# A change to a kernel

A Trainium2 kernel in raw Bass. Each change is traced through the code before it is run; then its result is given, and at the end why.

## The inputs

The reference program's inputs, by name, type and shape:

~~~text
x: float32 [3125, 256]
src: int32 [100000]
dst: int32 [100000]
node_type_24: int32 [3125]
L0_gnn_emb: float32 [24, 256]
L0_gnn_le_W1: float32 [1024, 512]
L0_gnn_le_b1: float32 [1024]
L0_gnn_ln_g: float32 [1024]
L0_gnn_ln_b: float32 [1024]
L0_gnn_le_W2: float32 [256, 1024]
L0_gnn_le_b2: float32 [256]
L0_gnn_W1: float32 [256, 256]
L0_gnn_al1: float32 [4, 64]
L0_gnn_ar1: float32 [4, 64]
L0_gnn_b1: float32 [256]
L0_gnn_W2: float32 [256, 256]
L0_gnn_al2: float32 [4, 64]
L0_gnn_ar2: float32 [4, 64]
L0_gnn_b2: float32 [256]
L0_ffn_gate_w: float32 [256, 8]
L0_ffn_gate_b: float32 [8]
L0_ffn_w1: float32 [8, 256, 1024]
L0_ffn_b1: float32 [8, 1024]
L0_ffn_w2: float32 [8, 1024, 256]
L0_ffn_b2: float32 [8, 256]
L1_gnn_W_w: float32 [256, 256]
L1_gnn_W_b: float32 [256]
L1_gnn_U_w: float32 [256, 256]
L1_gnn_U_b: float32 [256]
L1_gnn_V_w: float32 [256, 256]
L1_gnn_V_b: float32 [256]
L1_gnn_attn_l: float32 [256]
L1_gnn_attn_r: float32 [256]
L1_gnn_gamma: float32 [256]
L1_gnn_beta: float32 [256]
L1_ffn_W1: float32 [256, 1024]
L1_ffn_b1: float32 [1024]
L1_ffn_Wg: float32 [1024, 8]
L1_ffn_bg: float32 [8]
L1_ffn_Wd: float32 [8, 1024, 256]
L1_ffn_bd: float32 [8, 256]
~~~

## The kernel

This version passes the check below. Parts that the changes do not touch are left out, as marked.

~~~python
from contextlib import ExitStack
import numpy as np
import concourse.bass as bass
from concourse import mybir
F32 = mybir.dt.float32
BF16 = mybir.dt.bfloat16
I32 = mybir.dt.int32
U32 = mybir.dt.uint32
ALU = mybir.AluOpType
ACT = mybir.ActivationFunctionType
AX = mybir.AxisListType
ds = bass.ds
P = 128
N = 3125
D = 256
NB = -(-N // P)
NP = NB * P
TAIL = N - (NB - 1) * P
E = 100000
EC = -(-E // P)
ET = 4
EG = ET * P
NG = (E + NB * (EG - 1)) // EG
UN = 4
NG = -(-NG // UN) * UN
GC = -(-NG // P)
H = 4
HD = D // H
HW = HD + 1
NC = 24
F = 1024
FC = F // P
KC = D // P
NE = 8
CAP = max(1, -(-5 * N // (4 * NE)))
# ... lines 36 to 50 left out
CW = 20
NL = 4
CK = NB * CW
SPAN = [(0, 8), (2, 12), (6, 16), (8, 20)]
FULL = ET - 1
# ... lines 56 to 59 left out
DC = 512
MT = P // H
NQ = -(-HW // MT)
NDC = -(-N // DC)
# ... lines 64 to 67 left out
QC = QR + QM
# ... lines 69 to 72 left out
QP = 32
# ... lines 74 to 76 left out
def skewed(eng, count, unroll, front, back, peel=0):
# ... lines 78 to 109 left out
    def sb(name, shape, dt=F32):
        return ctx.enter_context(nc.sbuf_tensor(stage + name, shape, dt))
# ... lines 112 to 120 left out
    def sem(name):
        sems.append(nc.alloc_semaphore(stage + name))
        return sems[-1]
# ... lines 124 to 129 left out
def ln_finish(nc, v, mv, st, rstd, s_st, s_var, s_std, eps, base=0):
# ... lines 131 to 143 left out
        self.nc, self.C, self.A, self.p = nc, C, A, p
# ... lines 145 to 222 left out
        to = below[:, b:b + 1] if b else below[:, NB:NB + 1]
# ... lines 224 to 231 left out
        sb, ps, sem = alloc(nc, ctx, "sort_")
# ... lines 233 to 238 left out
        to = [sb(f"to{k}", [P, 1], I32) for k in range(2)]
# ... lines 240 to 325 left out
def stage_encode_count(nc, C, A):
    with ExitStack() as ctx:
        sb, ps, sem = alloc(nc, ctx, "encode_")
        w1 = sb("w1", [P, KC, F]); w21 = sb("w21", [P, FC, D + 2 * H]); b21 = sb("b21", [P, D + 2 * H]); lab_w = sb("lab_w", [ST, F], BF16)
        gcol = sb("gcol", [P, FC]); bcol = sb("bcol", [P, FC]); iotaS = sb("iotaS", [P, ST])
        mv = sb("mv", [P, NB * 2]); rstd = sb("rstd", [P, NB])
        d0i = sb("d0i", [1, CG], I32); keyT = sb("keyT", [P, 2, ET * CP]); lowT = sb("lowT", [P, 2, ET * CP]); ramp16 = sb("ramp16", [P, CK], U16)
        s_w = sem("s_w")
# ... lines 334 to 354 left out
            s_v = sem("s_v"); s_key = sem("s_key"); s_low = sem("s_low"); s_d0 = sem("s_d0"); s_d0T = sem("s_d0T"); s_turn = sem("s_turn"); s_tab = sem("s_tab")
            s_st = sem("s_st"); s_var = sem("s_var"); s_std = sem("s_std"); s_bad = sem("s_bad"); s_sum = sem("s_sum"); s_lim = sem("s_lim")
            s_stk = sem("s_stk"); s_emb = sem("s_emb"); s_hi = sem("s_hi"); s_rest = sem("s_rest"); s_lw = sem("s_lw")
            s_wa = sem("s_wa"); s_wac = sem("s_wac"); s_b2 = sem("s_b2"); s_p = sem("s_p"); s_pc = sem("s_pc")
# ... lines 359 to 578 left out
        sb, ps, sem = alloc(nc, ctx, "mix_")
        one = sb("one", [P, 1])
        xn = [sb(f"xn{k}", [P, D]) for k in range(2)]
        oh = [sb(f"ohl{k}", [P, ST]) for k in range(2)]
        xT = [sb(f"xT{k}", [P, KC * P]) for k in range(2)]
# ... lines 584 to 589 left out
        p_c = [ps(f"p_c{k}", [P, 512]) for k in range(2)]
# ... lines 591 to 598 left out
        def own(g, j):
            lo, hi = SPAN[j]
# ... lines 601 to 606 left out
        def to_count(g, j):
            lo, hi = (0, CW) if j == FULL else SPAN[j]
# ... lines 609 to 611 left out
        with nc.Block(no_gpsimd_drain=True) as block:
# ... lines 613 to 629 left out
            def _(v):
# ... lines 631 to 648 left out
                def moments(b):
                    for c in range(2):
                        v.wait_ge(s_u, b * 2 + c + 1)
                        nc.vector.bn_stats(st2[:, c, :], p_u[:, c, :]).then_inc(s_bn, 1)
                    v.wait_ge(s_bn, b * 3 + 2)
                    if b >= 1:
                        v.wait_ge(s_z, b * 2)
                    nc.vector.bn_aggr(mv2[:, :], st2[:, :, :].rearrange("p a s -> p (a s)")).then_inc(s_bn, 1)
                    v.wait_ge(s_bn, b * 3 + 3)
                    nc.vector.tensor_scalar(sd2[:, :], mv2[:, 1:2], 1e-5, None, ALU.add).then_inc(s_var2, 1)
                def inverse(b):
                    v.wait_ge(s_sd, b + 1)
                    nc.vector.reciprocal(rs2[:, :], sd2[:, :]).then_inc(s_rs, 1)
                    v.wait_ge(s_rs, b + 1)
                    nc.vector.scalar_tensor_tensor(out=off2[:, :], in0=mv2[:, 0:1], scalar=-1.0, in1=rs2[:, :], op0=ALU.mult, op1=ALU.mult).then_inc(s_off2, 1)
# ... lines 664 to 829 left out
def stage_scores(nc, C, layer):
    with ExitStack() as ctx:
        sb, ps, sem = alloc(nc, ctx, f"scores{layer}_")
# ... lines 833 to 835 left out
        p_t = ps("p_t", [P, 512]); p_b = ps("p_b", [P, 512]); p_r = ps("p_r", [P, 512])
        s_v = sem("s_v"); s_t = sem("s_t"); s_bc = sem("s_bc"); s_y = sem("s_y"); s_dd = sem("s_dd"); s_e = sem("s_e"); s_rise = sem("s_rise")
# ... lines 838 to 840 left out
        with nc.Block(no_gpsimd_drain=True) as block:
            @block.sync
            def _(sp):
# ... lines 844 to 848 left out
                for c in range(2):
                    rows = C.rise_d[c * DC // P * H:(c + 1) * DC // P * H, :]
# ... lines 851 to 884 left out
            def _(act):
# ... lines 886 to 888 left out
                nc.scalar.activation(feat[:, :, HD], dd[:, :, :].rearrange("p b h -> p (b h)"), ACT.Exp).then_inc(s_e, 1)
                nc.scalar.activation(C.steep[:, :], dd[:, :, :].rearrange("p b h -> p (b h)"), ACT.Exp, scale=SLOPE - 1.0).then_inc(s_e, 1)
                act.wait_ge(s_rT, 1)
                nc.scalar.copy(riseT[:, :], p_r[0:NB * H, 0:P]).then_inc(s_rc, 1)
            @block.tensor
            def _(pe):
                pe.wait_ge(s_v, 5)
                nc.tensor.transpose(p_t[0:2 * H, 0:P], ext[:, :], C.ident[:, :]).then_inc(s_t, 1)
                pe.wait_ge(s_v, 7)
# ... lines 898 to 904 stand in the diff
        W = [sb(f"W{k}", [P, H, DC]) for k in range(3)]
        part = sb("part", [P, NQ, DC])
# ... lines 907 to 912 stand in the diff
        def blocks(c):
            return -(-width(c) // P)
# ... lines 915 to 920 stand in the diff
                        rows = C.rise_d[c * (DC // P) * H:(c * (DC // P) + blocks(c)) * H, :]
                        sp.dma_start(B[c % 2][:, 0:blocks(c), :, :].rearrange("p b h d -> p (b h d)"),
                                     rows.rearrange("r d -> (r d)").partition_broadcast(P)).then_inc(s_B[c % 2], 16)
# ... lines 924 to 929 stand in the diff
                        if c >= 2:
                            v.wait_ge(s_B[c % 2], 16 * (c // 2))
                        for q in range(NB):
# ... lines 933 to 938 stand in the diff
                                    count = C.cnt[:, q, c * DC:c * DC + n]
                                else:
                                    out, rise = W[t % 3][:, h, 0:n].rearrange("p (b d) -> p b d", d=P), B[c % 2][:, 0:blocks(c), h, :]
                                    count = C.cnt[:, q, c * DC:c * DC + n].rearrange("p (b d) -> p b d", d=P)
                                o = nc.vector.scalar_tensor_tensor(out=out, in0=rise, scalar=C.steep[:, q * H + h:q * H + h + 1], in1=count,
                                                                   op0=ALU.max, op1=ALU.mult)
# ... lines 945 to 950 stand in the diff
                    def take(c):
                        n = width(c)
                        act.wait_ge(s_mm, (c + 1) * NB)
                        if c > 0:
                            act.wait_ge(s_r, c * (DC // P))
                        for a in range(NQ):
                            nc.scalar.copy(part[:, a, 0:n], p_o[c % 2][:, a, 0:n]).then_inc(s_part, 1)
                    def keep(c):
                        for b in range(blocks(c)):
                            u = c * (DC // P) + b
                            rows = min(P, width(c) - b * P)
# ... lines 962 to 964 left out
                            to = C.acc[0:rows, u * H * HW:(u + 1) * H * HW].rearrange("p (h d) -> p h d", h=H)
# ... lines 966 to 974 stand in the diff
                    def turn(c, b):
                        u = c * (DC // P) + b
                        rows = min(P, width(c) - b * P)
                        if b == 0:
                            pe.wait_ge(s_part, (c + 1) * NQ)
                        if u >= 2:
                            pe.wait_ge(s_acc, (u - 1) * NQ)
                        for a in range(NQ):
                            t = nc.tensor.transpose(p_r[u % 2][0:rows, a, :], part[:, a, b * P:b * P + rows], C.ident[:, :])
                        t.then_inc(s_r, 1)
                    for c in range(NDC):
                        n = width(c)
                        for q in range(NB):
# ... lines 988 to 990 left out
                            for a in range(NQ):
                                lo = min(a * MT, HW - MT)
# ... lines 993 to 1002 left out
def stage_attend(nc, C, A, table, layer):
    with ExitStack() as ctx:
        sb, ps, sem = alloc(nc, ctx, f"attend{layer}_")
# ... lines 1006 to 1015 left out
        e1 = sb("e1", [P, NB * H]); mn = sb("mn", [P, NB * H]); dm = sb("dm", [P, H])
        resc = [sb(f"resc{k}", [P, H]) for k in range(2)]
        sc = sb("sc", [P, ET, H]); sl = sb("sl", [P, ET, H])
# ... lines 1019 to 1025 stand in the diff
        s_red = sem("s_red"); s_m = sem("s_m"); s_em = sem("s_em"); s_dm = sem("s_dm"); s_rc = sem("s_rc")
        s_ex = sem("s_ex"); s_sc = sem("s_sc"); s_sl = sem("s_sl"); s_p = sem("s_p"); s_pm = sem("s_pm"); s_gw = sem("s_gw")
        s_sg = sem("s_sg"); s_acc = sem("s_acc")
        HD4 = H * HW
        tables = Tables(nc, C, A, sb, sem, p_oT, [t.rearrange("p c h d -> p (c h d)") for t in (Gw[0][:, :, :, :], Gw[1][:, :, :, :])] + [G[0][:, :, :].rearrange("p c d -> p (c d)")])
        em3 = C.em[:, :].rearrange("p (b t) -> p b t", t=2 * H)
        with nc.Block(no_gpsimd_drain=True) as block:
            @block.sync
            def _(sp):
                with when_near(C, sp, 0):
                    tables.sync(sp)
                    def load(g, k, i):
                        off = sp.value_load(C.gofs[0:1, ds(g, 1)], min_val=0, max_val=E)
# ... lines 1039 to 1062 left out
            def _(v):
                with when_near(C, v, 0):
# ... lines 1065 to 1069 left out
                    e13 = e1[:, :].rearrange("p (b h) -> p b h", h=H)
# ... lines 1071 to 1141 left out
                    with v.Fori(1, NG // UN - 1) as i:
                        for k in range(UN):
                            step(i * UN + k, k)
# ... lines 1145 to 1150 stand in the diff
                    def front(g, k):
                        act.wait_ge(s_T, g + 1)
                        nc.scalar.copy(ohT[k % 2][:, :], p_oT[:, :]).then_inc(s_cp, 1)
                        nc.scalar.copy(elT[k % 2][:, :], p_eT[0:H, :]).then_inc(s_cp, 1)
                        nc.scalar.activation(pen[k % 2][:, :], p_oT[:, :], ACT.Copy, bias=-1.0).then_inc(s_cp, 1)
# ... lines 1156 to 1171 left out
            def _(pe):
                with when_near(C, pe, 0):
# ... lines 1174 to 1215 left out
                    with pe.Fori(0, NG // UN - 1) as i:
                        for k in range(UN):
                            step(i * UN + k, k)
                    for g in range(NG - UN, NG):
                        step(g, g % UN, last=g == NG - 1)
def stage_between(nc, C, A):
# ... lines 1222 to 1233 stand in the diff
        with nc.Block(no_gpsimd_drain=True) as block:
            @block.sync
            def _(sp):
# ... lines 1237 to 1274 stand in the diff
                        act.wait_ge(s_f, b - 1)
                    for c in range(KC):
                        nc.scalar.activation(hT[b % 2][:, c * P:c * P + P], p_t[b % 2][:, c * P:c * P + P], ACT.Relu, bias=cols[:, c:c + 1]).then_inc(s_tc, 1)
# ... lines 1278 to 1291 stand in the diff
                for b in range(NB):
                    pe.wait_ge(s_tc, (b + 1) * KC)
# ... lines 1294 to 1298 left out
                    if b + 2 < NB:
                        turn(b + 2)
# ... lines 1301 to 1307 stand in the diff
        xa = sb("xa", [P, NB, D])
        xT = [sb(f"xTr{k}", [P, KC * P]) for k in range(2)]
        lg = sb("lg", [P, NB, NE]); top = sb("top", [P, NB]); cand = sb("cand", [P, NB, NE]); ahead = sb("ahead", [P, NE])
        ixf = sb("ixf", [P, NB]); ex = sb("ex", [P, NB, NE]); sm = sb("sm", [P, NB])
        one = sb("one", [P, NB, NE]); up = sb("up", [P, P]); onesq = sb("onesq2", [P, P])
        tot = sb("tot", [P, NB, NE]); run = sb("run", [P, NE, NB]); pos3 = sb("pos3", [P, NB, NE]); pos = sb("pos", [P, NB])
        drop = sb("drop", [P, NB]); base = sb("base", [P, NB])
# ... lines 1315 to 1329 stand in the diff
                full = E // EC
                rows = A["dst"][0:full * EC].rearrange("(p c) -> p c", c=EC)
                sp.dma_start(C.edst[0:full // 16 * 16, :], rows[0:full // 16 * 16, :]).then_inc(s_next, 16)
                sp.dma_start(C.edst[full // 16 * 16:full, :], rows[full // 16 * 16:full, :]).then_inc(s_next, 16)
                sp.dma_start(C.edst[full:full + 1, 0:E - full * EC], A["dst"][full * EC:E].rearrange("(p c) -> p c", p=1)).then_inc(s_next, 16)
                for e in range(2):
                    sp.dma_start(C.ew1[e][:, :, :], A["ew1"][e * D:(e + 1) * D, :].rearrange("(c p) f -> p c f", p=P)).then_inc(s_next, 16)
# ... lines 1337 to 1346 left out
            def _(gp):
                nc.gpsimd.memset(C.edst[:, :], -1).then_inc(s_fill, 1)
                nc.gpsimd.memset(up[:, :], 1.0).then_inc(s_pl, 1)
                nc.gpsimd.iota(vali[:, :], pattern=[[P, NB]], base=0, channel_multiplier=1).then_inc(s_pl, 1)
                gp.wait_ge(s_pl, 2)
                nc.gpsimd.affine_select(out=up[:, :], in_=up[:, :], compare_op=ALU.is_gt, fill=0.0, base=0,
                                        pattern=[[1, P]], channel_multiplier=-1).then_inc(s_pl, 1)
                for k in range(2):
                    nc.gpsimd.memset(C.exi[k][:, :, :], 0.0).then_inc(s_fill, 1)
                gp.wait_ge(s_fill, 3)
# ... lines 1357 to 1381 stand in the diff
                    nc.vector.scalar_tensor_tensor(out=x, in0=t1[b % 2][:, :], scalar=0.0, in1=x, op0=ALU.max, op1=ALU.add).then_inc(s_e3, 1)
                def stats(b):
                    v.wait_ge(s_e3, b + 1)
                    nc.vector.bn_stats(st[:, b * 6:b * 6 + 6], C.X[:, b * D:(b + 1) * D]).then_inc(s_st, 1)
                def moments(b):
                    v.wait_ge(s_st, b + 1)
                    nc.vector.bn_aggr(mv[:, b * 2:b * 2 + 2], st[:, b * 6:b * 6 + 6]).then_inc(s_mv, 1)
                def variance(b):
                    v.wait_ge(s_mv, b + 1)
                    nc.vector.tensor_scalar(rstd[:, b:b + 1], mv[:, b * 2 + 1:b * 2 + 2], 1e-5, None, ALU.add).then_inc(s_var, 1)
# ... lines 1392 to 1417 stand in the diff
                v.wait_ge(s_lc, 1)
                nc.vector.tensor_reduce(top[:, :], lg[:, :, :], AX.X, ALU.max).then_inc(s_top, 1)
                nc.vector.tensor_scalar(ahead[:, :], C.iota[:, 0:NE], float(-NE), None, ALU.add).then_inc(s_top, 1)
                v.wait_ge(s_top, 2)
                nc.vector.tensor_tensor(ex[:, :, :], lg[:, :, :], top[:, :].unsqueeze(2).broadcast_to([P, NB, NE]), ALU.subtract).then_inc(s_ex0, 1)
                nc.vector.tensor_tensor(cand[:, :, :], lg[:, :, :], top[:, :].unsqueeze(2).broadcast_to([P, NB, NE]), ALU.is_equal).then_inc(s_top, 1)
                v.wait_ge(s_top, 3)
                nc.vector.tensor_tensor(cand[:, :, :], cand[:, :, :], ahead[:, :].unsqueeze(1).broadcast_to([P, NB, NE]), ALU.mult).then_inc(s_top, 1)
                v.wait_ge(s_top, 4)
# ... lines 1427 to 1462 stand in the diff
                v.wait_ge(s_lane, 3)
                nc.vector.tensor_scalar(tilei[:, :], toi[:, :], P.bit_length() - 1, None, ALU.arith_shift_right).then_inc(s_lane, 1)
# ... lines 1465 to 1474 left out
                for b in range(0, NB, 5):
# ... lines 1476 to 1502 stand in the diff
                        pe.wait_ge(s_tc, b - 1)
                    for c in range(KC):
                        t = nc.tensor.transpose(p_t[b % 2][:, c * P:c * P + P], xa[:, b, c * P:c * P + P], C.ident[:, :])
                    t.then_inc(s_t, 1)
                turn(0)
                for b in range(NB):
                    if b + 1 < NB:
                        turn(b + 1)
                    pe.wait_ge(s_tc, b + 1)
                    for kc in range(KC):
# ... lines 1513 to 1519 stand in the diff
                nc.tensor.matmul(p_c[:, 1, 0:NB * NE], onesq[:, :], o, start=True, stop=True).then_inc(s_cs, 1)
                pe.wait_ge(s_nil, 2)
                for n in range(10):
                    nc.tensor.matmul(p_t[n % 2][:, :], nil[:, 0:P], nil[:, :], start=True, stop=True)
# ... lines 1524 to 1530 left out
def stage_experts(nc, C, A):
    with ExitStack() as ctx:
        sb, ps, sem = alloc(nc, ctx, "experts_")
        TS = TF + 1; wide = [P] * TF + [LEFT]
        w1, w2, b1, b2, dst = C.ew1, C.ew2, C.eb1, C.eb2, C.edst
        xi = C.exi
        xT = sb("xTe", [P, KC, CAP]); hT = sb("hTe", [P, FC, CAP])
        y = sb("ye", [P, D]); safe = [sb(f"safe{k}", [P, TS, D]) for k in range(2)]
        fin = sb("fin", [P, D], U32); real = sb("real", [P, D], U32); held = sb("held", [P, D])
        p_t = ps("p_te", [P, KC, 512]); p_h = ps("p_he", [P, 2, 512]); p_y = ps("p_ye", [P, 2, 512]); p_q = ps("p_q", [P, 512])
        s_x = [sem(f"s_x{k}") for k in range(2)]; s_w1 = [sem(f"s_w1_{k}") for k in range(2)]; s_w2 = [sem(f"s_w2_{k}") for k in range(2)]
        s_t = sem("s_t"); s_tc = sem("s_tc"); s_h = sem("s_h"); s_hc = sem("s_hc")
# ... lines 1543 to 1555 left out
        def load_quarter(eng, q, s_ix):
            off = eng.value_load(edge0i[0:1, q:q + 1], min_val=0, max_val=E)
# ... lines 1558 to 1790 left out
def stage_gated_in(nc, C, A):
    with ExitStack() as ctx:
        sb, ps, sem = alloc(nc, ctx, "gated_in_")
# ... lines 1794 to 1802 left out
        p_t = [ps(f"p_tg{k}", [P, 512]) for k in range(2)]; p_a = [ps(f"p_ag{k}", [P, 2, 512]) for k in range(2)]
        s_rs = sem("s_rs"); s_sp = sem("s_sp"); s_spg = sem("s_spg"); s_pass = sem("s_pass")
        s_w = sem("s_w"); s_yb = [sem(f"s_yb{k}") for k in range(4)]; s_y = sem("s_y"); s_ya = sem("s_ya"); s_st = sem("s_st"); s_var = sem("s_var"); s_std = sem("s_std")
# ... lines 1806 to 1929 left out
                def normal(b, k):
                    act.wait_ge(s_off, b + 1)
                    if b >= 2:
                        act.wait_ge(s_t, b - 1)
                        act.wait_ge(s_x, b - 1)
                    nc.scalar.activation(xn[k][:, :], C.X[:, b * D:(b + 1) * D], ACT.Identity, bias=off[:, b:b + 1], scale=rstd[:, b:b + 1]).then_inc(s_xn, 1)
# ... lines 1936 to 1993 left out
        sb, ps, sem = alloc(nc, ctx, "strips_")
# ... lines 1995 to 2002 left out
        b1 = sb("b1", [P, FC]); wgp = sb("wgp", [P, FC, QP]); sel = sb("sel", [P, NE]); LT = sb("LT", [P, P])
        st = sb("st", [P, 6]); mv = sb("mv", [P, 2]); rstd = sb("rstd", [P, 1]); st2 = sb("st2", [P, 6]); mv2 = sb("mv2", [P, 2]); rstd2 = sb("rstd2", [P, 1])
        xn = [sb(f"xn{k}", [P, D]) for k in range(2)]; xT = sb("xT", [P, KC * P]); HT = sb("HT", [P, F]); hrow = sb("hrow", [P, F])
# ... lines 2006 to 2011 left out
        s_u = [sem(f"s_u{k}") for k in range(2)]; s_w = sem("s_w"); s_wg = sem("s_wg"); s_l4 = sem("s_l4"); s_lt = sem("s_lt"); s_d = sem("s_d"); s_ur = sem("s_ur"); s_var = sem("s_var"); s_std = sem("s_std")
# ... lines 2013 to 2344 left out
        sb, ps, sem = alloc(nc, ctx, "gated_")
        C.acc3 = C.Wd[:, 0:NB * 2 * D]; C.wr3 = sb("wr3", [P, NB * 3 * D], BF16)
        C.ix = sb("ixall", [P, NG * ET, 2], I32); C.dl = sb("dlall", [P, NG * ET])
# ... lines 2348 to 2513 left out
def stage_gate(nc, C, A):
    with ExitStack() as ctx:
        sb, ps, sem = alloc(nc, ctx, "gate_")
        U = [sb(f"U{k}", [P, D]) for k in range(4)]; S = [sb(f"S{k}", [P, 2 * D]) for k in range(4)]; t1 = sb("t1", [P, D])
# ... lines 2518 to 2520 left out
        s_w = sem("s_w"); s_u = [sem(f"s_u{k}") for k in range(4)]; s_r = sem("s_r"); s_ur = sem("s_ur"); s_q = sem("s_q")
        s_var = sem("s_var"); s_std = sem("s_std"); s_inv = sem("s_inv"); s_var2 = sem("s_var2"); s_std2 = sem("s_std2"); s_inv2 = sem("s_inv2")
# ... lines 2523 to 2525 left out
        xT = [sb(f"xT{k}", [P, KC * P]) for k in range(2)]
# ... lines 2527 to 2529 left out
        p_t = [ps(f"p_t{k}", [P, 512]) for k in range(2)]; p_h = [ps(f"p_h{k}", [P, 2, 512]) for k in range(2)]; p_l = ps("p_l", [P, 512]); p_r = ps("p_r", [P, 512])
# ... lines 2531 to 2534 left out
        with nc.Block(no_gpsimd_drain=True) as block:
# ... lines 2536 to 2631 left out
            def _(act):
                with when_even(C, act, 0):
# ... lines 2634 to 2637 left out
                    def root2(c):
                        lo, hi = chunk(c)
                        act.wait_ge(s_var2, c + 1)
                        nc.scalar.activation(rstd2[:, lo:hi], rstd2[:, lo:hi], ACT.Sqrt).then_inc(s_std2, 1)
                    def rows(b):
# ... lines 2643 to 2696 left out
def stage_dense(nc, C, A, out):
    with ExitStack() as ctx:
        sb, ps, sem = alloc(nc, ctx, "dense_")
# ... lines 2700 to 2703 left out
        one = sb("one", [P, NB, NE]); tot = sb("tot", [P, NB, NE]); run = sb("run", [P, NE, NB]); pos3 = sb("pos3", [P, NB, NE])
# ... lines 2705 to 2712 left out
        p_c = ps("p_c", [P, 512]); p_w = ps("p_w", [P, 512]); p_t = [ps(f"p_t{k}", [P, 2, 512]) for k in range(2)]; p_y = [ps(f"p_y{k}", [P, 512]) for k in range(2)]
        s_bd = sem("s_bd"); s_top = sem("s_top"); s_ex0 = sem("s_ex0"); s_e1 = sem("s_e1"); s_v = sem("s_v"); s_pl = sem("s_pl"); s_one = sem("s_one"); s_cs = sem("s_cs")
        s_node = sem("s_node"); s_lane = sem("s_lane"); s_in = sem("s_in"); s_mark = sem("s_mark"); s_w = sem("s_w"); s_where = sem("s_where"); s_expert = sem("s_expert"); s_room = sem("s_room")
        s_x = [sem(f"s_x{k}") for k in range(4)]; s_t = sem("s_t"); s_hc = sem("s_hc"); s_wt = sem("s_wt")
# ... lines 2717 to 2911 left out
def build(nc, A, out):
    C = Consts()
    C.edge_rows = P * EC + P * QC
    def dram(name, shape, dt=F32):
        return nc.dram_tensor(name, shape, dt, kind="Internal").ap()
    C.edges = dram("edges_d", (C.edge_rows, 2), I32)
    C.gtab_d = dram("gtab_d", (2, GC * P), I32)
    C.tab1 = dram("tab1_d", (NP, TW))
    C.tab2 = dram("tab2_d", (NP, TW))
    C.tab3 = dram("tab3_d", (NP, 2 * D))
    C.rise_d = dram("rise_d", (NB * H, P))
    C.u_d = dram("u_d", (NP, D))
    C.wr_d = dram("wr_d", (3, NP, D), BF16)
    C.hx_d = dram("hx_d", (NP, F + D))
    C.dlr_d = dram("dlr_d", (NB * QC * H, P), BF16)
    C.agg_d = dram("agg_d", (NP, 2 * D))
    C.xa_d = dram("xa_d", (NP, D))
    C.ffn_out = dram("ffn_out_d", (NE * CAP, D))
    with ExitStack() as ctx:
        sb, ps, sem = alloc(nc, ctx)
        C.X = sb("X", [P, NB * D])
        C.ident = sb("ident", [P, P]); C.bigi = sb("bigi", [P, P], BF16); C.identb = sb("identb", [P, P], BF16); C.iota = sb("iota", [P, P]); C.lab = sb("lab", [P, NB])
        C.gofs = sb("gofs", [1, GC * P], I32); C.gblk = sb("gblk_r", [1, GC * P], I32)
        C.gblkb = sb("gblkb", [P, GC * P], I32); C.gbase = sb("gbase", [P, GC * P])
        C.kept = sb("kept", [P, NB]); C.back = sb("back", [P, NB], I32)
        C.unsorted = sb("unsorted", [P, 1], I32); C.even = sb("even", [P, 1], I32)
        with ExitStack() as first:
            sb, ps, sem = alloc(nc, first)
            C.em = sb("em", [P, NB * 2 * H])
# ... lines 2941 to 2943 left out
            C.feat = sb("feat", [P, NB * H * HW])
            counts = ExitStack()
            C.cnt = counts.enter_context(nc.sbuf_tensor("cnt", [P, NB, CN], U8, side="right"))
# ... lines 2947 to 2964 stand in the diff
            def early(name, shape, dt=F32):
# ... lines 2966 to 2970 left out
        sb, ps, sem = alloc(nc, ctx)
        C.lg = sb("lg", [P, NB, NE])
# ... lines 2973 to 3019 left out
~~~

## The check

Each version is built for the chip and then run in the instruction-level simulator with its race detector on. The run must end, and the outputs must be finite and agree with the reference within bounds. A version can fail by a data race, a semaphore race, a deadlock, NaN or inf, wrong values, a read of memory that it has not written, or a refusal by the build. The simulator fills memory that was never written with NaN and refuses most reads of bytes that still belong to an earlier tile.

## Change 1, to the kernel above

~~~diff
--- before.py
+++ after.py
@@ -898,7 +898,7 @@
                 nc.tensor.matmul(p_b[:, 0:2 * H], ones[:, :], diag[:, :], start=True, stop=True).then_inc(s_bc, 1)
                 pe.wait_ge(s_rise, 1)
                 nc.tensor.transpose(p_r[0:NB * H, 0:P], rise[:, :], C.ident[:, :]).then_inc(s_rT, 1)
-def stage_attend_dense(nc, C, layer):
+def stage_attend_dense(nc, C, A, layer):
     with ExitStack() as ctx:
         sb, ps, sem = alloc(nc, ctx, f"dense{layer}_")
         B = C.B
@@ -907,6 +907,8 @@
         p_o = [ps(f"p_o{k}", [P, NQ, DC]) for k in range(2)]; p_r = [ps(f"p_r{k}", [P, NQ, P]) for k in range(2)]
         s_B = [sem(f"s_B{k}") for k in range(2)]; s_W = sem("s_W"); s_mm = sem("s_mm"); s_part = sem("s_part")
         s_r = sem("s_r"); s_acc = sem("s_acc"); s_pad = sem("s_pad"); s_used = sem("s_used")
+        s_den = sem("s_den"); s_norm = sem("s_norm"); s_next = sem("s_next")
+        share = C.em[:, 0:NB * H]; acc = C.acc[:, :].rearrange("p (b h d) -> p b h d", h=H, d=HW)
         feat = C.feat[:, :].rearrange("p (b h d) -> p b h d", h=H, d=HW)
         def width(c):
             return min(DC, N - c * DC)
@@ -915,6 +917,11 @@
         with nc.Block(no_gpsimd_drain=True) as block:
             @block.sync
             def _(sp):
+                if layer == 1:
+                    sp.dma_start(C.cols1[:, :], A["b1"].rearrange("(c p) -> p c", p=P), allow_slow_non_contiguous=True).then_inc(s_next, 16)
+                else:
+                    sp.dma_start(C.bias2[:, :], A["b2"].partition_broadcast(P)).then_inc(s_next, 16)
+                sp.wait_ge(s_next, 16)
                 with when_near(C, sp, 1):
                     for c in range(2, NDC):
                         sp.wait_ge(s_used, c - 1)
@@ -924,6 +931,13 @@
             @block.vector
             def _(v):
                 with when_near(C, v, 1):
+                    def shares(c):
+                        lo, n = c * (DC // P), blocks(c)
+                        v.wait_ge(s_acc, (lo + n) * NQ)
+                        of = share[:, lo * H:(lo + n) * H]
+                        nc.vector.tensor_scalar(of.rearrange("p (b h) -> p b h", h=H), acc[:, lo:lo + n, :, HD], 1e-9, None, ALU.max).then_inc(s_den, 1)
+                        v.wait_ge(s_den, 2 * c + 1)
+                        nc.vector.reciprocal(of, of).then_inc(s_den, 1)
                     nc.vector.memset(C.acc[:, (NB - 1) * H * HW:NB * H * HW], 0.0).then_inc(s_pad, 1)
                     for c in range(NDC):
                         n = width(c)
@@ -933,6 +947,8 @@
                             t = c * NB + q
                             if t >= 3:
                                 v.wait_ge(s_mm, t - 2)
+                            if q == 2 + DC // P + 5 and c >= 1:
+                                shares(c - 1)
                             for h in range(H):
                                 if n % P:
                                     out, rise = W[t % 3][:, h, 0:n], B[c % 2][:, 0, h, 0:n]
@@ -945,6 +961,8 @@
                                 o.then_inc(s_W, 1)
                         v.wait_ge(s_W, (c + 1) * NB * H)
                         v.sem_inc(s_used, 1)
+                    shares(NDC - 1)
+                    v.wait_ge(s_den, 2 * NDC)
             @block.scalar
             def _(act):
                 with when_near(C, act, 1):
@@ -966,9 +984,16 @@
                             for a in range(NQ):
                                 lo, hi = a * MT, min(HW, (a + 1) * MT)
                                 nc.scalar.copy(to[:, :, lo:hi], p_r[u % 2][0:rows, a, :].rearrange("p (h d) -> p h d", h=H)[:, :, MT - (hi - lo):MT]).then_inc(s_acc, 1)
+                    def normal(c):
+                        act.wait_ge(s_den, 2 * c + 2)
+                        for u in range(c * (DC // P), c * (DC // P) + blocks(c)):
+                            for h in range(H):
+                                nc.scalar.activation(acc[:, u, h, 0:HD], acc[:, u, h, 0:HD], ACT.Copy, scale=share[:, u * H + h:u * H + h + 1]).then_inc(s_norm, 1)
                     for c in range(NDC):
                         take(c)
                         keep(c)
+                        normal(c)
+                    act.wait_ge(s_norm, NB * H)
             @block.tensor
             def _(pe):
                 with when_near(C, pe, 1):
@@ -1019,7 +1044,7 @@
         Gw = [sb(f"Gw{k}", [P, ET, H, HW]) for k in range(2)]
         p_oT = ps("p_oT", [P, 512]); p_eT = ps("p_eT", [P, 512]); p_bc = ps("p_bc", [P, 2, 512])
         p_ex = ps("p_ex", [P, ET, 2 * H]); p_sg = [ps(f"p_sg{k}", [P, H * HW]) for k in range(2)]
-        s_ix = [sem(f"s_ix{k}") for k in range(UN)]
+        s_ix = [sem(f"s_ix{k}") for k in range(UN)]; s_div = sem("s_div")
         s_g = [sem(f"s_g{k}") for k in range(UN)]
         s_use = sem("s_use"); s_init = sem("s_init"); s_sel = sem("s_sel"); s_go = sem("s_go")
         s_dl = sem("s_dl"); s_oh = sem("s_oh"); s_T = sem("s_T"); s_cp = sem("s_cp"); s_bc = sem("s_bc")
@@ -1145,6 +1170,16 @@
                     for g in range(NG - UN, NG):
                         step(g, g % UN, last=g == NG - 1)
                     accumulate(NG - 1, (NG - 1) % UN, block_of(NG - 1))
+                    acc4 = C.acc[:, :].rearrange("p (b h d) -> p b h d", h=H, d=HW)
+                    v.wait_ge(s_acc, NG * 2)
+                    nc.vector.tensor_scalar(e13, acc4[:, :, :, HD], 1e-9, None, ALU.max).then_inc(s_div, 1)
+                    v.wait_ge(s_div, 1)
+                    nc.vector.reciprocal(e1[:, :], e1[:, :]).then_inc(s_div, 1)
+                    v.wait_ge(s_div, 2)
+                    for b in range(NB):
+                        rows = acc4[:, b, :, 0:HD]
+                        nc.vector.tensor_tensor(rows, rows, e1[:, b * H:(b + 1) * H].unsqueeze(2).broadcast_to([P, H, HD]), ALU.mult).then_inc(s_div, 1)
+                    v.wait_ge(s_div, 2 + NB)
             @block.scalar
             def _(act):
                 with when_near(C, act, 0):
@@ -1222,12 +1257,11 @@
     with ExitStack() as ctx:
         sb, ps, sem = alloc(nc, ctx, "between_")
         wg = sb("wg2", [P, KC, D + 2 * H]); wgr = sb("wgr2", [P, KC, D]); alr = sb("alr2", [P, KC, 2 * H])
-        den = sb("den", [P, NB * H])
-        cols = sb("bias1", [P, KC])
-        h1 = [sb(f"h1_{k}", [P, D]) for k in range(3)]
+        cols = C.cols1
+        acc = C.acc[:, :].rearrange("p (b h d) -> p b h d", h=H, d=HW)
         hT = [sb(f"h1T{k}", [P, KC * P]) for k in range(2)]
         p_a = ps("p_a", [P, 512]); p_t = [ps(f"p_t{k}", [P, 512]) for k in range(2)]; p_f = [ps(f"p_fb{k}", [P, 512]) for k in range(2)]
-        s_w = sem("s_w"); s_wa = sem("s_wa"); s_wac = sem("s_wac"); s_den = sem("s_den"); s_h = sem("s_h")
+        s_w = sem("s_w"); s_wa = sem("s_wa"); s_wac = sem("s_wac")
         s_t = sem("s_t"); s_tc = sem("s_tc"); s_f = sem("s_f"); s_row = sem("s_row")
         s_rowd = sem("s_rowd")
         feat = C.feat[:, :].rearrange("p (b h d) -> p b h d", h=H, d=HW)
@@ -1237,38 +1271,21 @@
                 sp.dma_start(wg[:, :, 0:D], A["W2T"].rearrange("(c p) f -> p c f", p=P)).then_inc(s_w, 16)
                 sp.dma_start(wgr[:, :, :], A["W2"].rearrange("(c p) f -> p c f", p=P)).then_inc(s_w, 16)
                 sp.dma_start(alr[:, :, :], A["alr2"].rearrange("(c p) f -> p c f", p=P)).then_inc(s_w, 16)
-                sp.dma_start(cols[:, :], A["b1"].rearrange("(c p) -> p c", p=P), allow_slow_non_contiguous=True).then_inc(s_w, 16)
                 for b in range(NB):
                     sp.wait_ge(s_row, b * 2 + 2)
                     store_features(sp, C, C.tab2, b, s_rowd)
                 sp.wait_ge(s_rowd, 32 * NB)
             @block.vector
             def _(v):
-                acc4 = C.acc[:, :].rearrange("p (b h d) -> p b h d", h=H, d=HW)
-                nc.vector.tensor_scalar(den[:, :].rearrange("p (b h) -> p b h", h=H), acc4[:, :, :, HD], 1e-9, None, ALU.max).then_inc(s_den, 1)
-                v.wait_ge(s_den, 1)
-                nc.vector.reciprocal(den[:, :], den[:, :]).then_inc(s_den, 1)
-                v.wait_ge(s_den, 2)
-                def divide(b):
-                    a = C.acc[:, b * H * HW:(b + 1) * H * HW].rearrange("p (h d) -> p h d", h=H)[:, :, 0:HD]
-                    if b >= 3:
-                        v.wait_ge(s_t, b - 2)
-                    nc.vector.tensor_tensor(h1[b % 3][:, :].rearrange("p (h d) -> p h d", h=H), a,
-                                            den[:, b * H:(b + 1) * H].unsqueeze(2).broadcast_to([P, H, HD]), ALU.mult).then_inc(s_h, 1)
-                for b in range(3):
-                    divide(b)
                 v.wait_ge(s_wa, 1)
-                v.wait_ge(s_w, 64)
+                v.wait_ge(s_w, 48)
                 nc.vector.tensor_copy(wg[:, :, D:D + 2 * H], p_a[:, 0:KC * 2 * H].rearrange("p (c h) -> p c h", c=KC)).then_inc(s_wac, 1)
                 for b in range(NB):
                     v.wait_ge(s_f, b + 1)
                     nc.vector.tensor_copy(feat[:, b, :, 0:HD], p_f[b % 2][:, 0:D].rearrange("p (h d) -> p h d", h=H)).then_inc(s_row, 1)
                     nc.vector.tensor_copy(C.ler[:, b * 2 * H:(b + 1) * 2 * H], p_f[b % 2][:, D:D + 2 * H]).then_inc(s_row, 1)
-                    if b + 3 < NB:
-                        divide(b + 3)
             @block.scalar
             def _(act):
-                act.wait_ge(s_w, 64)
                 for b in range(NB):
                     act.wait_ge(s_t, b + 1)
                     if b >= 2:
@@ -1278,14 +1295,13 @@
             @block.tensor
             def _(pe):
                 def turn(b):
-                    pe.wait_ge(s_h, b + 1)
                     if b >= 2:
                         pe.wait_ge(s_tc, (b - 1) * KC)
                     for c in range(KC):
-                        t = nc.tensor.transpose(p_t[b % 2][:, c * P:c * P + P], h1[b % 3][:, c * P:c * P + P], C.ident[:, :])
+                        t = nc.tensor.transpose(p_t[b % 2][:, c * P:c * P + P], acc[:, b, c * H // KC:(c + 1) * H // KC, 0:HD], C.ident[:, :])
                     t.then_inc(s_t, 1)
                 turn(0)
-                pe.wait_ge(s_w, 64)
+                pe.wait_ge(s_w, 48)
                 project_attention_vectors(nc, p_a, wgr, alr, s_wa)
                 turn(1)
                 pe.wait_ge(s_wac, 1)
@@ -1301,7 +1317,7 @@
 def stage_route(nc, C, A):
     with ExitStack() as ctx:
         sb, ps, sem = alloc(nc, ctx, "route_")
-        bias = sb("bias2", [P, D]); den = sb("den2", [P, NB * H])
+        bias = C.bias2; off = sb("off", [P, NB])
         gw = sb("gw", [P, KC, NE]); gb = sb("gb", [P, NE])
         t1 = [sb(f"t1_{k}", [P, D]) for k in range(2)]
         st = sb("st", [P, NB * 6]); mv = sb("mv", [P, NB * 2]); rstd = sb("rstd", [P, NB])
@@ -1315,15 +1331,14 @@
         slf = sb("slf", [P, NB]); toi = sb("toi", [P, NB], I32); tilei = sb("tilei", [P, NB], I32); tile = sb("tile", [P, NB]); lane = sb("lane", [P, NB]); node = sb("node", [P, NB])
         inlane = sb("inlane", [P, NB, P]); intile = sb("intile", [P, NB, NX]); marks = sb("marks", [P, NB, 2, NX]); nil = sb("nil", [P, 512], BF16); vali = sb("vali", [P, NB], I32); val = sb("val", [P, NB])
         p_t = [ps(f"p_tr{k}", [P, 512]) for k in range(2)]; p_l = ps("p_l", [P, 512]); p_c = ps("p_c", [P, 2, 512])
-        s_w = sem("s_w"); s_pl = sem("s_pl"); s_v = sem("s_v"); s_e1 = sem("s_e1"); s_e2 = sem("s_e2"); s_e3 = sem("s_e3")
-        s_st = sem("s_st"); s_mv = sem("s_mv"); s_var = sem("s_var"); s_std = sem("s_std"); s_inv = sem("s_inv"); s_top = sem("s_top")
+        s_w = sem("s_w"); s_pl = sem("s_pl"); s_v = sem("s_v"); s_e2 = sem("s_e2"); s_e3 = sem("s_e3")
+        s_st = sem("s_st"); s_mv = sem("s_mv"); s_var = sem("s_var"); s_std = sem("s_std"); s_inv = sem("s_inv"); s_off = sem("s_off"); s_top = sem("s_top")
         s_xa = sem("s_xa"); s_t = sem("s_t"); s_tc = sem("s_tc"); s_l = sem("s_l"); s_lc = sem("s_lc"); s_one = sem("s_one"); s_cs = sem("s_cs")
         s_ex0 = sem("s_ex0"); s_ex1 = sem("s_ex1"); s_lane = sem("s_lane"); s_mark = sem("s_mark"); s_in = sem("s_in"); s_tab = sem("s_tab"); s_out = sem("s_out"); s_xad = sem("s_xad"); s_nil = sem("s_nil")
         s_fill = sem("s_fill"); s_next = sem("s_next")
         with nc.Block(no_gpsimd_drain=True) as block:
             @block.sync
             def _(sp):
-                sp.dma_start(bias[:, :], A["b2"].partition_broadcast(P)).then_inc(s_w, 16)
                 sp.dma_start(gw[:, :, :], A["gate_w"].rearrange("(c p) e -> p c e", p=P)).then_inc(s_w, 16)
                 sp.dma_start(gb[:, :], A["gate_b"].partition_broadcast(P)).then_inc(s_w, 16)
                 sp.wait_ge(s_fill, 1)
@@ -1357,25 +1372,16 @@
             @block.vector
             def _(v):
                 acc4 = C.acc[:, :].rearrange("p (b h d) -> p b h d", h=H, d=HW)
-                nc.vector.tensor_scalar(den[:, :].rearrange("p (b h) -> p b h", h=H), acc4[:, :, :, HD], 1e-9, None, ALU.max).then_inc(s_v, 1)
-                v.wait_ge(s_v, 1)
-                nc.vector.reciprocal(den[:, :], den[:, :]).then_inc(s_v, 1)
                 nc.vector.memset(onesq[:, :], 1.0).then_inc(s_v, 1)
-                v.wait_ge(s_w, 48)
-                v.wait_ge(s_v, 3)
                 v.wait_ge(s_pl, 3)
                 nc.vector.tensor_scalar(val[:, :], vali[:, :], float(N), None, ALU.is_lt).then_inc(s_v, 1)
                 nc.vector.tensor_scalar(node[:, :], vali[:, :], float(-N), None, ALU.add).then_inc(s_nil, 1)
                 nc.vector.memset(nil[:, :], 0.0).then_inc(s_nil, 1)
-                def divide(b):
-                    a = C.acc[:, b * H * HW:(b + 1) * H * HW].rearrange("p (h d) -> p h d", h=H)[:, :, 0:HD]
+                def shifted(b):
                     if b >= 2:
                         v.wait_ge(s_e3, b - 1)
-                    nc.vector.tensor_tensor(t1[b % 2][:, :].rearrange("p (h d) -> p h d", h=H), a,
-                                            den[:, b * H:(b + 1) * H].unsqueeze(2).broadcast_to([P, H, HD]), ALU.mult).then_inc(s_e1, 1)
-                def shifted(b):
-                    v.wait_ge(s_e1, b + 1)
-                    nc.vector.tensor_tensor(t1[b % 2][:, :], t1[b % 2][:, :], bias[:, :], ALU.add).then_inc(s_e2, 1)
+                    nc.vector.tensor_tensor(t1[b % 2][:, :].rearrange("p (h d) -> p h d", h=H), acc4[:, b, :, 0:HD],
+                                            bias[:, :].rearrange("p (h d) -> p h d", h=H), ALU.add).then_inc(s_e2, 1)
                 def summed(b):
                     v.wait_ge(s_e2, b + 1)
                     x = C.X[:, b * D:(b + 1) * D]
@@ -1392,26 +1398,26 @@
                 def inverse(b):
                     v.wait_ge(s_std, b + 1)
                     nc.vector.reciprocal(rstd[:, b:b + 1], rstd[:, b:b + 1]).then_inc(s_inv, 1)
-                def normalised(b):
+                def offset(b):
                     v.wait_ge(s_inv, b + 1)
-                    nc.vector.tensor_scalar(xa[:, b, 0:D], C.X[:, b * D:b * D + D], mv[:, 2 * b:2 * b + 1], rstd[:, b:b + 1], ALU.subtract, ALU.mult).then_inc(s_xa, 1)
-                for b in range(NB + 2):
+                    nc.vector.scalar_tensor_tensor(out=off[:, b:b + 1], in0=mv[:, 2 * b:2 * b + 1], scalar=-1.0, in1=rstd[:, b:b + 1],
+                                                   op0=ALU.mult, op1=ALU.mult).then_inc(s_off, 1)
+                for b in range(NB + 4):
                     if b < NB:
-                        divide(b)
+                        shifted(b)
+                    if 2 <= b < NB + 2:
+                        moments(b - 2)
+                    if 4 <= b:
+                        offset(b - 4)
                     if 1 <= b <= NB:
                         stats(b - 1)
-                    if b >= 2:
-                        inverse(b - 2)
-                    if b < NB:
-                        shifted(b)
-                    if 1 <= b <= NB:
-                        moments(b - 1)
-                    if b >= 2:
-                        normalised(b - 2)
                     if b < NB:
                         summed(b)
-                    if 1 <= b <= NB:
-                        variance(b - 1)
+                    if 2 <= b < NB + 2:
+                        variance(b - 2)
+                    if 3 <= b < NB + 3:
+                        inverse(b - 3)
+                v.wait_ge(s_w, 32)
                 v.wait_ge(s_l, NB)
                 nc.vector.tensor_tensor(lg[:, :, :], p_l[:, 0:NB * NE].rearrange("p (b e) -> p b e", e=NE),
                                         gb[:, :].unsqueeze(1).broadcast_to([P, NB, NE]), ALU.add).then_inc(s_lc, 1)
@@ -1427,36 +1433,36 @@
                 nc.vector.tensor_reduce(ixf[:, :], cand[:, :, :], AX.X, ALU.min).then_inc(s_top, 1)
                 v.wait_ge(s_top, 5)
                 nc.vector.tensor_scalar(ixf[:, :], ixf[:, :], float(NE), None, ALU.add).then_inc(s_v, 1)
-                v.wait_ge(s_v, 5)
+                v.wait_ge(s_v, 3)
                 nc.vector.tensor_tensor(one[:, :, :], C.iota[:, 0:NE].unsqueeze(1).broadcast_to([P, NB, NE]),
                                         ixf[:, :].unsqueeze(2).broadcast_to([P, NB, NE]), ALU.is_equal).then_inc(s_v, 1)
-                v.wait_ge(s_v, 6)
+                v.wait_ge(s_v, 4)
                 nc.vector.tensor_tensor(one[:, :, :], one[:, :, :], val[:, :].unsqueeze(2).broadcast_to([P, NB, NE]), ALU.mult).then_inc(s_one, 1)
                 v.wait_ge(s_ex1, 1)
                 nc.vector.tensor_reduce(sm[:, :], ex[:, :, :], AX.X, ALU.add).then_inc(s_v, 1)
-                v.wait_ge(s_v, 7)
+                v.wait_ge(s_v, 5)
                 nc.vector.reciprocal(sm[:, :], sm[:, :]).then_inc(s_v, 1)
                 v.wait_ge(s_cs, 1)
                 nc.vector.tensor_copy(tot[:, :, :], p_c[:, 1, 0:NB * NE].rearrange("p (b e) -> p b e", e=NE)).then_inc(s_v, 1)
-                v.wait_ge(s_v, 9)
+                v.wait_ge(s_v, 7)
                 for e in range(NE):
                     nc.vector.tensor_tensor_scan(run[:, e, :], tot[:, :, e], tot[:, :, e], 0.0, ALU.add, ALU.bypass).then_inc(s_v, 1)
+                v.wait_ge(s_v, 7 + NE)
+                nc.vector.tensor_tensor(pos3[:, :, :], run[:, :, :].rearrange("p e b -> p b e"), tot[:, :, :], ALU.subtract).then_inc(s_v, 1)
+                v.wait_ge(s_v, 8 + NE)
+                nc.vector.tensor_tensor(pos3[:, :, :], pos3[:, :, :], p_c[:, 0, 0:NB * NE].rearrange("p (b e) -> p b e", e=NE), ALU.add).then_inc(s_v, 1)
                 v.wait_ge(s_v, 9 + NE)
-                nc.vector.tensor_tensor(pos3[:, :, :], run[:, :, :].rearrange("p e b -> p b e"), tot[:, :, :], ALU.subtract).then_inc(s_v, 1)
+                nc.vector.tensor_tensor(pos3[:, :, :], pos3[:, :, :], one[:, :, :], ALU.mult).then_inc(s_v, 1)
                 v.wait_ge(s_v, 10 + NE)
-                nc.vector.tensor_tensor(pos3[:, :, :], pos3[:, :, :], p_c[:, 0, 0:NB * NE].rearrange("p (b e) -> p b e", e=NE), ALU.add).then_inc(s_v, 1)
-                v.wait_ge(s_v, 11 + NE)
-                nc.vector.tensor_tensor(pos3[:, :, :], pos3[:, :, :], one[:, :, :], ALU.mult).then_inc(s_v, 1)
-                v.wait_ge(s_v, 12 + NE)
                 nc.vector.tensor_reduce(pos[:, :], pos3[:, :, :], AX.X, ALU.add).then_inc(s_v, 1)
                 nc.vector.tensor_scalar(base[:, :], ixf[:, :], float(CS), None, ALU.mult).then_inc(s_v, 1)
-                v.wait_ge(s_v, 14 + NE)
+                v.wait_ge(s_v, 12 + NE)
                 nc.vector.scalar_tensor_tensor(out=C.kept[:, :], in0=pos[:, :], scalar=float(CAP), in1=val[:, :], op0=ALU.is_lt, op1=ALU.mult).then_inc(s_v, 1)
                 nc.vector.tensor_tensor(slf[:, :], base[:, :], pos[:, :], ALU.add).then_inc(s_v, 1)
-                v.wait_ge(s_v, 16 + NE)
+                v.wait_ge(s_v, 14 + NE)
                 nc.vector.tensor_scalar(drop[:, :], C.kept[:, :], float(-NE * CS), float(NE * CS), ALU.mult, ALU.add).then_inc(s_v, 1)
                 nc.vector.tensor_tensor(sm[:, :], sm[:, :], C.kept[:, :], ALU.mult).then_inc(s_lane, 1)
-                v.wait_ge(s_v, 17 + NE)
+                v.wait_ge(s_v, 15 + NE)
                 nc.vector.tensor_tensor(slf[:, :], slf[:, :], drop[:, :], ALU.add).then_inc(s_lane, 1)
                 v.wait_ge(s_lane, 2)
                 nc.vector.tensor_copy(toi[:, :], slf[:, :]).then_inc(s_lane, 1)
@@ -1476,27 +1482,30 @@
                     nc.vector.tensor_tensor(inlane[:, b:b + 5, :], C.iota[:, 0:P].unsqueeze(1).broadcast_to([P, 5, P]),
                                             lane[:, b:b + 5].unsqueeze(2).broadcast_to([P, 5, P]), ALU.is_equal).then_inc(s_in, 1)
                 nc.vector.tensor_scalar(pos[:, :], pos[:, :], float(CAP - 1), None, ALU.min).then_inc(s_v, 1)
-                v.wait_ge(s_v, 18 + NE)
+                v.wait_ge(s_v, 16 + NE)
                 nc.vector.scalar_tensor_tensor(out=C.back[:, :], in0=ixf[:, :], scalar=float(CAP), in1=pos[:, :], op0=ALU.mult, op1=ALU.add).then_inc(s_v, 1)
                 v.wait_ge(s_tab, 1)
                 nc.vector.tensor_scalar(C.ewhere[:, :], p_l[:, 0:NX], float(N), None, ALU.add).then_inc(s_out, 1)
                 nc.vector.tensor_copy(C.eshare[:, :], p_l[:, NX:2 * NX]).then_inc(s_out, 1)
             @block.scalar
             def _(act):
-                for b in range(NB + 1):
+                for b in range(NB + 3):
                     if b < NB:
                         act.wait_ge(s_var, b + 1)
                         nc.scalar.activation(rstd[:, b:b + 1], rstd[:, b:b + 1], ACT.Sqrt).then_inc(s_std, 1)
-                    if b >= 1:
-                        act.wait_ge(s_t, b)
-                        if b >= 3:
-                            act.wait_ge(s_l, b - 2)
-                        nc.scalar.copy(xT[(b - 1) % 2][:, :], p_t[(b - 1) % 2][:, 0:KC * P]).then_inc(s_tc, 1)
+                    if b >= 3:
+                        act.wait_ge(s_t, b - 2)
+                        if b >= 5:
+                            act.wait_ge(s_l, b - 4)
+                        nc.scalar.copy(xT[(b - 3) % 2][:, :], p_t[(b - 3) % 2][:, 0:KC * P]).then_inc(s_tc, 1)
+                    if 2 <= b < NB + 2:
+                        act.wait_ge(s_off, b - 1)
+                        nc.scalar.activation(xa[:, b - 2, 0:D], C.X[:, (b - 2) * D:(b - 1) * D], ACT.Identity, bias=off[:, b - 2:b - 1], scale=rstd[:, b - 2:b - 1]).then_inc(s_xa, 1)
                 act.wait_ge(s_ex0, 1)
                 nc.scalar.activation(ex[:, :, :], ex[:, :, :], ACT.Exp).then_inc(s_ex1, 1)
             @block.tensor
             def _(pe):
-                pe.wait_ge(s_w, 48)
+                pe.wait_ge(s_w, 32)
                 def turn(b):
                     pe.wait_ge(s_xa, b + 1)
                     if b >= 2:
@@ -1513,7 +1522,7 @@
                         t = nc.tensor.matmul(p_l[:, b * NE:b * NE + NE], xT[b % 2][:, kc * P:kc * P + P], gw[:, kc, :], start=(kc == 0), stop=(kc == KC - 1))
                     t.then_inc(s_l, 1)
                 pe.wait_ge(s_pl, 3)
-                pe.wait_ge(s_v, 3)
+                pe.wait_ge(s_v, 1)
                 pe.wait_ge(s_one, 1)
                 o = one[:, :, :].rearrange("p b e -> p (b e)")
                 nc.tensor.matmul(p_c[:, 0, 0:NB * NE], up[:, :], o, start=True, stop=True)
@@ -2947,18 +2956,19 @@
             stage_encode_count(nc, C, A)
             stage_sort(nc, C, A)
             C.acc = sb("acc", [P, NB * H * HW])
+            C.cols1 = sb("cols1", [P, KC]); C.bias2 = sb("bias2", [P, D])
             with ExitStack() as layer:
                 sb, ps, sem = alloc(nc, layer, "layer1_")
                 C.B = [sb(f"B{k}", [P, DC // P, H, P]) for k in range(2)]
                 stage_scores(nc, C, 1)
-                stage_attend_dense(nc, C, 1)
+                stage_attend_dense(nc, C, A, 1)
             stage_attend(nc, C, A, C.tab1, 1)
             stage_between(nc, C, A)
             with ExitStack() as layer:
                 sb, ps, sem = alloc(nc, layer, "layer2_")
                 C.B = [sb(f"B{k}", [P, DC // P, H, P]) for k in range(2)]
                 stage_scores(nc, C, 2)
-                stage_attend_dense(nc, C, 2)
+                stage_attend_dense(nc, C, A, 2)
             stage_attend(nc, C, A, C.tab2, 2)
             counts.close()
             ahead = ExitStack()
~~~

### Trace

**Step 1. Inventory.**
- Dense attention takes `A`. It gains `s_den`, `s_norm`, `s_next`, `share` (first NB*H columns of `C.em`) and a view `acc`.
- Sync loads `C.cols1` (layer 1) or `C.bias2` (layer 2). Vector gains `shares`, scalar gains `normal`.
- `stage_attend`: `s_div`, and a division of `C.acc` in place.
- `stage_between`: `den`, `h1`, `cols`, one DMA and `divide` go. Transposes read `C.acc`. `s_w` waits 64 become 48.
- `stage_route`: `den`, `divide` and the bias DMA go, and `off`/`s_off` arrive. `s_v` waits drop by 2, `xa` moves to scalar, and loops are re-staggered.
- `build`: `C.cols1` and `C.bias2` allocated after `C.acc`.

**Step 2. Constants.** NB=25, TAIL=53, H=4, HD=64, HW=65, MT=32, NQ=3, NDC=7, DC//P=4. `blocks(6)` is 1, since the width is 53.

**Step 3. Dense, first trips.** At c=1, q=11, `shares(0)` waits `s_acc` ≥ 12, the copies of `keep(0)`. Can that stall vector for ever?
- `take(0)` needs `s_mm` 25, and chunk 0's W tiles are already issued. The tensor queue's `turn(0,b)` calls stand in lines left out (993-1002).
- Vector has issued W up to t=35 by then, so any turn placed at q ≤ 10 of chunk 1 is reachable. The constant `2 + DC // P + 5` matches turns near q=2..5.
- Scalar then enters `normal(0)`, waiting `s_den` ≥ 2. `shares(0)` raises `s_den` to 1, waits for 1, then raises it to 2.
- Scalar delays `take(1)` until vector passes q=11. Vector itself needs only `s_mm` t-2 and `s_acc` 12, neither of which needs `take(1)`. No cycle is visible.

**Step 4. Middle and last.** c=4 calls `shares(3)`: lo=12, n=4, `s_acc` 48, `s_den` 7 then 8, and `normal(3)` waits 8. `shares(6)` after the loop has lo=24, n=1: `s_acc` 75, `s_den` 13 then 14, matching `2 * NDC`. `s_norm` totals 25*4=100 = `NB * H`.

**Step 5. Does scalar read its own copies too early in `normal`?** `act.wait_ge(s_den, 2 * c + 2)` follows vector's wait on every `s_acc` increment of those blocks, so completion is carried across. Later `keep` calls write other blocks. Column HD, read by vector, is outside `0:HD`.

**Step 6. Rows 53..127 of block 24.** Vector's memset fills them with 0.0 under `s_pad`. Its consumer is in left-out lines. `shares(6)` runs after `s_acc` 75. There the share is 1e9 and 0*1e9 is 0, finite.

**Step 7. `share` inside `C.em`.** Columns 0:100 of 200. Its printed use is `em3` in `stage_attend`, guarded by `when_near(C, ..., 0)`; the dense work is under 1. No printed line reads `em` in the dense branch. Operand legality: a ScalarE ACTIVATE accepts a [P,1] pointer scale, so Copy with `scale=share[...]` has a legal form.

**Step 8. Attend tail.** `v.wait_ge(s_acc, NG * 2)` assumes two increments per group; `accumulate` is left out. Then `e13` is overwritten (1), the reciprocal runs after the wait (2), and 25 multiplies end at 27 = `2 + NB`. Each multiply is in place with identical access patterns, and blocks are disjoint.

**Step 9. Between.**
- `c * H // KC` gives heads 0:2 and 2:4, each 2*64=128 elements, in the order `h1` had. The operand has two free dims of steps 65 and 1. The dim-0 step is one row, which is the partition rule.
- A stationary operand with several free dims is plausible: `part` is transposed back as `(h d)` with h=H, so the dense matmuls gather 4 heads by 32 columns. Whether the transpose builder accepts the shape, the Trainium skill does not say.
- Removed waits: `s_h` guarded `h1`, now absent; `acc` is finished at the previous block's end through `s_norm` and `s_div`. `s_w` has three DMAs, 48. Scalar's wait guarded `cols`, now loaded earlier and closed by `sp.wait_ge(s_next, 16)` outside the branch.
- `p_t` reuse still waits `s_tc`.

**Step 10. Route, vector.** Order at trip b: shifted(b), moments(b-2), offset(b-4), stats(b-1), summed(b), variance(b-2), inverse(b-3).
- b=0: shifted(0), summed(0) after `s_e2` 1.
- b=2: shifted(2) waits `s_e3` 1, so summed(0) has released `t1[0]`. moments(0) waits `s_st` 1, issued at b=1. variance(0) follows.
- b=3: inverse(0) needs `s_std` 1, from scalar after variance(0). b=4: offset(0) waits `s_inv` 1.
- b=28: offset(24). inverse(24) is at 27, variance(24) at 26, stats(24) at 25. All 25 are covered.

**Step 11. Route, scalar and tensor.** Could they lock?
- Scalar trip 2: sqrt(2) needs variance(2), vector trip 4; that trip's end needs `s_std` 2, already given. xa(0) needs offset(0), same trip.
- Scalar trip 5: copy of block 2 waits `s_t` 3 (xa(2) came at trip 4) and `s_l` 1. Matmul 0 follows turn(1), needing xa(1) and `s_tc` 1, both earlier.
- Trip 27: copy(24) with `s_t` 25 and `s_l` 23; xa(24) was issued at trip 26.
- The `xT` slot is safe: block b-3 waits on matmul b-5.
- Value: x*rstd + (-mean*rstd) is the old (x-mean)*rstd.

**Step 12. `s_v` recount.** memset 1, `val` 2, `ixf` 3, `is_equal` 4, `sm` 5, reciprocal 6, `tot` 7, scans 15, pos3 16, 17, 18, then pos and base 20, kept and slf 22, drop 23, min 24. The waits 3, 4, 5, 7, 15 (`7 + NE`), 16, 17, 18, 20, 22, 23, 24 match. Tensor's wait 1 is the `onesq` memset. `gb` is guarded by `v.wait_ge(s_w, 32)`. Lines 1465-1474 are unseen.

**Step 13. Space.** Growth is 1032 bytes. The dense stage is large: with a count row of at least 3125, `cnt` 78125, `acc` and `feat` 52000, `X` 25600, `B` 16384, `W` 24576 and `part` 6144 give 202829. Printed small tensors add roughly 8000, against about 208 KiB usable. The full total cannot be formed, but the printed part plus growth stays about 1 KB below.

**Step 14. Weighing.** No ordering, count or value fault appears. The riskiest new access is scalar's in-place scaling of `acc`, closed by `act.wait_ge(s_den, 2 * c + 2)`. What remains is a build refusal, from the three-dimensional transpose operand or from space. The forecast is a pass.

Verdict before the run: it passes the check (chance of passing: 77 in 100).

### Result

The version was refused by the build.

~~~text
AssertionError: matmul: the stationary operand (lhsT) lowers to [[6500, 128], [65, 2], [1, 64]], which must be a [K, M] pattern with exactly one free dimension (got 3 dims including the partition dim); slice or rearrange lhsT so its free dims merge (the compiler back end: "RHS AP can only have one free dimension")
  line 2966, in build: stage_between(nc, C, A)
  line 1295, in stage_between: @block.tensor
  line 1303, in _: turn(0)
  line 1301, in turn: t = nc.tensor.transpose(p_t[b % 2][:, c * P:c * P + P], acc[:, b, c * H // KC:(c + 1) * H // KC, 0:HD], C.ident[:, :])
~~~

## Trying a fix

The refusal concerns the first `turn(0)` in `stage_between`. At c=0 the change passes `acc[:, b, c * H // KC:(c + 1) * H // KC, 0:HD]` as the stationary operand. Each head row of `acc` has HW=65 columns and the slice keeps HD=64, so the heads do not merge: [65, 2] and [1, 64] remain behind the partition pair [6500, 128]. One free dimension is allowed. The old `h1` was compact and gave 128 adjacent columns. Step 9 saw this shape but called it plausible. The repair tried here gives each transpose one contiguous head while filling `p_t` in the old feature order. Head h supplies features h*64 to h*64+63, hence output partitions `h * HD % P` onward in chunk `h * HD // P`. Transposing per head keeps the removed `h1` copies removed.

~~~diff
--- before.py
+++ after.py
@@ -1298,6 +1298,7 @@
                     if b >= 2:
                         pe.wait_ge(s_tc, (b - 1) * KC)
-                    for c in range(KC):
-                        t = nc.tensor.transpose(p_t[b % 2][:, c * P:c * P + P], acc[:, b, c * H // KC:(c + 1) * H // KC, 0:HD], C.ident[:, :])
+                    for h in range(H):
+                        c, lo = h * HD // P, h * HD % P
+                        t = nc.tensor.transpose(p_t[b % 2][lo:lo + HD, c * P:c * P + P], acc[:, b, h, 0:HD], C.ident[:, :])
                     t.then_inc(s_t, 1)
                 turn(0)
~~~

Each stationary operand is now 128 partitions by 64 adjacent columns. Outputs start at partition 0 or 64, legal column tile positions, and four transposes fill the same 128 by 256 values. `s_t` still rises once per block, on the last transpose, so its waits keep their counts. No space is added. The risks are how the builder and race detector treat an output at partition 64, and a fault in `stage_route`, which the build had not reached. Chance of passing: 83 in 100.

The patched version was refused by the build.

~~~text
DOES NOT COMPILE: (Matmult: I-15794)Source Kernel "kernel:"File "kernel.py",line 1302 [INTERNAL_ERROR] [NCC_IBIR151] PSUM partition on transpose matrix multiplication outputs must be 0, got partition 64 instead!
[cut]
~~~

### A second try, on top of the first

The first fault is gone: the one-head stationary operand builds. The patch fell short in its output. The compiler back end requires a transpose to write from PSUM partition 0, and the message gives partition 64. That comes from `lo = h * HD % P`, which is 64 for heads 1 and 3, in the `nc.tensor.transpose` call of `turn`. The feature order in `hT` still needs those heads in partitions 64 to 127. The rule names transpose matrix multiplications. An ordinary matmul with the head as stationary operand and `C.ident` as moving operand computes `head.T @ identity`, the same values, and the Trainium skill's TensorE page lets an output's start partition at 0, 32, 64 or 96 pick the column tile. The repair tried here uses that form with `start=True, stop=True`, since each result is one complete group.

~~~diff
--- before.py
+++ after.py
@@ -1300,5 +1300,5 @@
                     for h in range(H):
                         c, lo = h * HD // P, h * HD % P
-                        t = nc.tensor.transpose(p_t[b % 2][lo:lo + HD, c * P:c * P + P], acc[:, b, h, 0:HD], C.ident[:, :])
+                        t = nc.tensor.matmul(p_t[b % 2][lo:lo + HD, c * P:c * P + P], acc[:, b, h, 0:HD], C.ident[:, :], start=True, stop=True)
                     t.then_inc(s_t, 1)
                 turn(0)
~~~

The shapes agree: 128 by 64 stationary, 128 by 128 moving, 64 by 128 out. Each `start=True` clears written-bits, not data, and nothing accumulates afterwards, so chunk 0 survives chunk 1. The last matmul still raises `s_t` once. Rounding in an fp32 product with ones and zeros should stay within the bounds. The remaining risks are the identity product meeting a non-finite value in `acc`, and a fault in `stage_route` that the refusals hid. Chance of passing: 83 in 100.

The patched version passed the check.

The run confirms the one-head stationary operand and an ordinary matmul whose output starts at partition 64, with values within the bounds; the patched version was not run on a chip. The patch cures the fault for the check and keeps `h1` and its copies gone, giving up two transposes per block for four identity products. The first try's "legal column tile positions" was false for a transpose, whose output has to start at partition 0.

## Why change 1 failed

Outside the DoubleRow perf modes, a TensorE stationary operand has to be a [K, M] pattern whose free dims merge into one; the builder's message gives this rule. Before the change, `divide` packed the quotients into `h1`, which kept every transpose operand one contiguous run. A second rule, from the compiler back end, binds the output: a transpose has to write from PSUM partition 0. An ordinary matmul is not under that rule, and with `C.ident` as moving operand it gives the same layout.

On a chip. The build refuses this version, so no program exists and nothing reaches a chip.

On a chip. The build refuses this version, so no program exists and nothing reaches a chip.

The trace in hindsight. Step 9 met the deciding operand, wrote "two free dims of steps 65 and 1", and called it "plausible". It tested the partition rule, which was not at issue. Its support was wrong: `part[:, a, b * P:b * P + rows]` has one contiguous free run, and the `(h d)` split belongs to the scalar copy that reads `p_r`. The printed `MT` and the `(h d)` split show only that the result holds 4 heads by 32 columns. The dense matmul calls are left out, so no printed line shows one stationary operand gathering them. The other printed transposes of data, from `ext[:, :]`, `rise[:, :]`, `xa[:, b, c * P:c * P + P]` and the old `h1[b % 3][:, c * P:c * P + P]`, have one free dimension too, so no printed call showed the new form being accepted.

Step 14 did name "the three-dimensional transpose operand" as a refusal risk, yet forecast a pass. In step 13 the sum 202829 is right, but "roughly 8000" is not itemised, so its 1 KB margin rests on a guess. The patched version adds no memory and passed, so space was not a fault.

To carry over. When a change drops a staging copy and feeds a TensorE transpose or stationary operand from the padded source, write out the lowered [step, count] pairs and check that the free dims merge into one. Here 64 columns from each of two rows of 65 could not, while 64 columns from one row are a single run. If the operand is then split, check where each output starts: a transpose has to write from PSUM partition 0.
